# A change to a kernel

A Trainium2 kernel in raw Bass. Each change is traced through the code before it is run; then its result is given, and at the end why.

## The inputs

From the reference program:

~~~python
kernel_name = 'mk_perceiver_d1_seqx_r4_0cb857'
~~~

The reference program's inputs, by name, type and shape:

~~~text
x: float32 [128, 32, 256]
ctx_1024: float32 [128, 257, 256]
L0_xattn_Wq: float32 [256, 256]
L0_xattn_Wkv: float32 [256, 512]
L0_attn_Wq: float32 [256, 256]
L0_attn_Wk: float32 [256, 256]
L0_attn_Wv: float32 [256, 256]
L0_ffn_W1: float32 [256, 64]
L0_ffn_b1: float32 [64]
L0_ffn_W2: float32 [64, 8]
L0_ffn_b2: float32 [8]
L0_ffn_Wa: float32 [8, 256, 1024]
L0_ffn_Wb: float32 [8, 1024, 256]
~~~

## The kernel

This version passes the check below. Parts that the changes do not touch are left out, as marked.

~~~python
from contextlib import ExitStack
import concourse.bass as bass
from concourse import mybir
F32 = mybir.dt.float32
I32 = mybir.dt.int32
ALU = mybir.AluOpType
ACT = mybir.ActivationFunctionType
AX = mybir.AxisListType
ds = bass.ds
P = 128
B, T, D = 128, 32, 256
KEYS = 257
DC = D // P
GB = P // T
NG = B // GB
NR = 4
EPS = 1e-5
SCALE = 1.0 / 16.0
# ... lines 19 to 24 left out
PAD = SLOTS * T
def wait_for(eng, sem, count):
    if isinstance(count, int) and count <= 0:
        return
    eng.wait_ge(sem, count)
def wait_alone(eng, sem, count, seen):
    if isinstance(count, int) and count <= 0:
# ... lines 32 to 34 left out
def constants(nc, new, m):
    m.ident = new.sb("ident", [P, P])
    m.ones = new.sb("ones", [P, P])
    m.batch_mask = new.sb("batch_mask", [P, GB])
    m.time_mask = new.sb("time_mask", [P, T])
# ... lines 40 to 44 left out
    def build(pool):
        step = m.const_step
# ... lines 47 to 50 left out
        done(pool.memset(m.ident[:, :], 0.0))
        pool.affine_select(out=m.ident[:, :], in_=m.ident[:, :], compare_op=ALU.not_equal, fill=1.0,
# ... lines 53 to 55 left out
        done(pool.memset(m.batch_mask[:, :], 1.0))
        done(pool.affine_select(out=m.batch_mask[:, :], in_=m.batch_mask[:, :], compare_op=ALU.is_ge,
                                fill=0.0, base=0, pattern=[[-T, GB]], channel_multiplier=1))
        pool.affine_select(out=m.batch_mask[:, :], in_=m.batch_mask[:, :], compare_op=ALU.is_ge,
                           fill=0.0, base=T - 1, pattern=[[T, GB]], channel_multiplier=-1).then_inc(m.made, 1)
        done(pool.memset(m.time_mask[:, :], 0.0))
        for j in range(GB):
            last = pool.affine_select(out=m.time_mask[:, :], in_=m.time_mask[:, :], compare_op=ALU.not_equal,
                                      fill=1.0, base=-T * j, pattern=[[-1, T]], channel_multiplier=1)
            if j < GB - 1:
# ... lines 66 to 70 left out
def attention(nc, new, m, psum, x, context, w):
    sb, sem = new.sb, new.sem
    ring = lambda name, shape, n=2: [sb(f"{name}{i}", shape) for i in range(n)]
    ident, x_all, ret_q = m.ident, m.x_all, m.ret_q
    ctx_rows = ring("ctx_rows", [P, GB, 2, D], NR)
    ctx_last = ring("ctx_last", [GB, D], NR)
    ctxT = ring("ctxT", [P, GB, DC, KEYS])
    xn = ring("xn", [P, D])
    xnT = ring("xnT_a", [P, DC, P])
    qT = ring("qT", [P, DC, P])
    probs = ring("probs", [P, KEYS])
    last_p = ring("last_p", [P, GB])
    pT = ring("pT", [P, 2, P])
    last_pT = ring("last_pT", [GB, P])
    pv = ring("pv", [P, D])
    pvT = ring("pvT", [P, DC, P])
    xn2 = ring("xn2", [P, D])
    xn2T = ring("xn2T", [P, DC, P])
    ev = ring("ev", [P, T])
    vprod, var_eps = sb("vprod", [P, D]), sb("var_eps", [P, 1])
    bn6a, bn2a, rstd_a = ring("bn6a", [P, 6]), ring("bn2a", [P, 2]), ring("rstd_a", [P, 1])
    bn6b, bn2b, rstd_b = ring("bn6b", [P, 6]), ring("bn2b", [P, 2]), ring("rstd_b", [P, 1])
    mx, nmx, rowsum, rinv, vs = (ring(n, [P, 1]) for n in ("mx", "nmx", "rowsum", "rinv", "vs"))
    x_wq, x_wkv = sb("x_wq", [P, DC, D]), sb("x_wkv", [P, DC, 2 * D])
    a_wq, a_wv = sb("a_wq", [P, DC, D]), sb("a_wv", [P, DC, D])
    w_T = ring("w_T", [P, 2, D], 3)
    qk = sb("qk", [P, DC, D])
    wv_sum = sb("wv_sum", [P, D])
# ... lines 99 to 107 stand in the diff
    psU = psum[7][0:T, 0:D]
    w_in, x_first, x_rest = sem("w_in"), sem("x_first"), sem("x_rest")
    ctx_in = [sem(f"ctx_in{r}") for r in range(NR)]
    wT_done, wT_copied, w_product, w_product_copied = (
        sem(n) for n in ("wT_done", "wT_copied", "w_product", "w_product_copied"))
    seen, pool_seen = m.seen, m.pool_seen
    eps_a, eps_b = sem("eps_a"), sem("eps_b")
    st_a, ag_a, rs_a, st_b, ag_b, rs_b, mx_done, rinv_done, vs_done = (
        sem(n) for n in ("st_a", "ag_a", "rs_a", "st_b", "ag_b", "rs_b", "mx_done", "rinv_done", "vs_done"))
    xn_ready, xn_turned, xnT_ready, q_done, qT_ready = (
        sem(n) for n in ("xn_ready", "xn_turned", "xnT_ready", "q_done", "qT_ready"))
    ctx_turned = [sem(f"ctx_turned{j}") for j in range(GB)]
    ctxT_ready = [sem(f"ctxT_ready{j}") for j in range(GB)]
    last_turned, lastT_ready = sem("last_turned"), sem("lastT_ready")
    s_done, nmx_ready, p_ready, lp_ready, p_turned, pT_ready, lpT_ready = (
        sem(n) for n in ("s_done", "nmx_ready", "p_ready", "lp_ready", "p_turned", "pT_ready", "lpT_ready"))
    pv_done, pv_ready, pv_turned, pvT_ready, y_done, x2_ready = (
        sem(n) for n in ("pv_done", "pv_ready", "pv_turned", "pvT_ready", "y_done", "x2_ready"))
    xn2_ready, xn2_turned, xn2T_ready, r_done, r_copied, ev_ready, u_done = (
        sem(n) for n in ("xn2_ready", "xn2_turned", "xn2T_ready", "r_done", "r_copied", "ev_ready", "u_done"))
    m.psU = psU
    W_LOADS = 5
    X_CHUNKS = 8
    XC = NG // X_CHUNKS
    x_v = x.rearrange("(g p) d -> p g d", p=P)
    rows_v = context[:, 0:2 * P, :].rearrange("b (p c) d -> p b c d", c=2)
# ... lines 134 to 145 stand in the diff
            m.build_constants(pool)
            pool.memset(zero[:, :], 0.0).then_inc(m.made, 1)
            def rstd_of(g, ag, rs, eps_added, bn2, rstd, ready):
                wait_for(pool, ready, g - 1)
                wait_alone(pool, ag, g + 1, pool_seen)
# ... lines 151 to 157 stand in the diff
                    rstd_of(i - 2, ag_b, rs_b, eps_b, bn2b[r % 2], rstd_b[r % 2], xn2_ready)
            iterations(pool, step)
        @block.sync
        def _(sp):
            sp.dma_start(x_all[:, 0:XC * D].rearrange("p (g d) -> p g d", d=D), x_v[:, 0:XC, :]).then_inc(x_first, 16)
            for t, v in ((x_wq, w["x_wq"]), (x_wkv, w["x_wkv"]), (a_wv, w["a_wv"]), (a_wq, w["a_wq"]), (m.a_wk, w["a_wk"])):
                sp.dma_start(t[:, :, :], v.rearrange("(c p) n -> p c n", p=P)).then_inc(w_in, 16)
            def load(g, r):
                wait_for(sp, pv_done, g - (NR - 1))
                sp.dma_start(ctx_rows[r][:, :, :, :], rows_v[:, ds(g * GB, GB), :, :]).then_inc(ctx_in[r], 16)
                sp.dma_start(ctx_last[r][:, :], last_v[ds(g * GB, GB), :]).then_inc(ctx_in[r], 16)
            for g in range(NR):
                load(g, g)
            for j in range(1, X_CHUNKS):
                sp.dma_start(x_all[:, j * XC * D:(j + 1) * XC * D].rearrange("p (g d) -> p g d", d=D),
                             x_v[:, j * XC:(j + 1) * XC, :]).then_inc(x_rest, 16)
            with sp.Fori(1, NG // NR) as k:
                for r in range(NR):
                    load(k * NR + r, r)
        @block.tensor
        def _(pe):
            pe.wait_ge(m.made, m.all_made)
            pe.wait_ge(w_in, 16 * W_LOADS)
            for i, src in enumerate((x_wq, x_wkv, a_wv)):
                for kc in range(2):
                    for dc in range(DC):
                        o = kc * D + dc * P
                        last = pe.transpose(psum[i][:, o:o + P], src[:, dc, kc * P:kc * P + P], ident[:, :])
                last.then_inc(wT_done, 1)
            pe.wait_ge(wT_copied, 3)
            for dc in range(DC):
                for kc in range(2):
                    last = pe.matmul(psum[3][:, dc * D:(dc + 1) * D], w_T[0][:, kc, dc * P:(dc + 1) * P],
                                     w_T[1][:, kc, :], start=(kc == 0), stop=(kc == 1))
            last.then_inc(w_product, 1)
            for kc in range(2):
                last = pe.matmul(psum[4][:, 0:D], m.ones[:, :], w_T[2][:, kc, :], start=(kc == 0), stop=(kc == 1))
            last.then_inc(w_product, 1)
# ... lines 196 to 205 stand in the diff
                            o = dc * 2 * P + c * P
# ... lines 207 to 293 stand in the diff
            copy = lambda o, i: act.activation(o, i, ACT.Copy)
            for i in range(3):
                act.wait_ge(wT_done, i + 1)
                copy(w_T[i][:, :, :], psum[i][:, :].rearrange("p (c n) -> p c n", c=2)).then_inc(wT_copied, 1)
            act.wait_ge(w_product, 1)
            copy(qk[:, :, :], psum[3][:, :].rearrange("p (c n) -> p c n", c=DC)).then_inc(w_product_copied, 1)
            act.wait_ge(w_product, 2)
            copy(wv_sum[:, :], psum[4][:, 0:D]).then_inc(w_product_copied, 1)
            def context_copy(f, pf, j):
                wait_for(act, ctx_turned[j], f + 1)
# ... lines 304 to 350 stand in the diff
                dve.tensor_copy(ctxT[pf][:, j, :, 0:2 * P], psC[j % 2][:, :].rearrange("p (c n) -> p c n", c=DC)) \
                    .then_inc(ctxT_ready[j], 1)
            def moments(src, g, st, ag, rs, bn6, bn2):
                dve.bn_stats(bn6[:, :], src).then_inc(st, 1)
                wait_for(dve, rs, g - 1)
                wait_alone(dve, st, g + 1, seen)
                dve.bn_aggr(bn2[:, :], bn6[:, :]).then_inc(ag, 1)
            def normalise(src, g, ag, rs, bn2, rstd, dst, free, free_at, ready):
                wait_for(dve, rs, g + 1)
# ... lines 360 to 426 stand in the diff
    pairs = steps // 2
    with eng.Fori(2, pairs) as k:
        for r in range(2):
            step(k * 2 + r, r)
    for i in range(2 * pairs, steps + tail):
        step(i, i % 2)
def retention(nc, new, m, psum, kept):
    sb, sem = new.sb, new.sem
    C = 4
    NCH = NG // C
    W = C * D
    ident, x_all, ret_q, xnT = m.ident, m.x_all, m.ret_q, m.xnT
    u = sb("u", [T, D])
    uT = sb("uT", [P, DC, T])
    state = [sb(f"state{i}", [P, DC, T]) for i in range(2)]
    spread = sb("spread", [P, GB, GB, T])
    s_rows = sb("s_rows", [P, D])
    bn6 = [sb(f"bn6_{i}", [P, C, 6]) for i in range(2)]
    bn2 = [sb(f"bn2_{i}", [P, C, 2]) for i in range(2)]
    veps = sb("veps", [P, C])
# ... lines 447 to 453 left out
    psT = psum[0:2]
    psM, psRows, m.psMean = psum[2], psum[3], psum[7]
    m.psMean_v = psum[7][:, 0:DC * B].rearrange("p (c b) -> p c b", c=DC)
# ... lines 457 to 461 left out
    copied = [sem(f"r_copied{j}") for j in range(2)]
    kept_v = kept.rearrange("(g p) d -> p g d", p=P)
    with nc.Block() as block:
        @block.sync
        def _(sp):
            with sp.Fori(0, NCH) as i:
                sp.wait_ge(s["kept_ready"], i + 1)
                sp.dma_start(kept_v[:, ds(i * C, C), :],
                             x_all[:, ds(i * W, W)].rearrange("p (g d) -> p g d", d=D)).then_inc(s["stored"], 16)
            sp.wait_ge(s["stored"], 16 * NCH)
        @block.gpsimd
        def _(pool):
            for b in range(GB):
                last = pool.tensor_copy(spread[:, :, b, :], ident[:, :].rearrange("p (q i) -> p q i", q=GB))
            last.then_inc(s["consts_made"], 1)
            pool.memset(half4[:, :], -0.5).then_inc(s["consts_made"], 1)
            pool.memset(xnT[:, :, B * T:], 0.0).then_inc(s["pads"], 1)
            pool.wait_ge(s["consts_made"], 2)
            pool.wait_ge(s["rows_copied"], 1)
            def step(i, r):
                if is_in(i, 0, NCH - 1):
                    qs = ret_q[:, ds(i * W, W)].rearrange("p (g d) -> p g d", d=D)
                    pool.tensor_tensor(qs, qs, s_rows[:, :].unsqueeze(1).to_broadcast([P, C, D]), ALU.mult) \
                        .then_inc(s["q_scaled"], 1)
                if is_in(i, 1, NCH):
                    j, rj = i - 1, 1 - r
                    wait_for(pool, s["nmr_done"], i - 2)
                    wait_for(pool, s["xn_done"], i - 2)
                    wait_for(pool, s["rstd_done"], i - 1)
                    wait_alone(pool, s["ag_done"], i, m.pool_seen)
                    pool.tensor_scalar(veps[:, :], bn2[rj][:, :, 1], EPS, None, ALU.add).then_inc(s["veps_done"], 1)
                    wait_for(pool, s["veps_done"], i)
                    pool.tensor_tensor(rstd[rj][:, :], veps[:, :], half4[:, :], ALU.pow).then_inc(s["rstd_done"], 1)
                if is_in(i, 2, NCH + 1):
                    xs = x_all[:, ds((i - 2) * W, W)]
                    wait_for(pool, s["xn_done"], i - 1)
                    pool.tensor_tensor(xs, xs, xn3[r][:, :, :].rearrange("p g d -> p (g d)"), ALU.add).then_inc(s["kept_ready"], 1)
            two_deep(pool, NCH, 2, step)
        @block.vector
        def _(dve):
            dve.tensor_copy(u[:, :], m.psU).then_inc(s["u_copied"], 1)
            dve.wait_ge(s["m_done"], 1)
            mT = psM[:, 0:DC * T].rearrange("p (c t) -> p c t", c=DC)
            dve.tensor_copy(state[0][:, :, :], mT).then_inc(s["scan"], 1)
            for n, span in enumerate(SPANS):
# ... lines 507 to 509 left out
                dve.scalar_tensor_tensor(out=b[:, :, 1 + span:], in0=a[:, :, 1:T - span], scalar=GAMMA ** span,
                                         in1=a[:, :, 1 + span:], op0=ALU.mult, op1=ALU.add).then_inc(s["scan"], 1)
# ... lines 512 to 514 left out
            dve.tensor_copy(s_rows[:, :].rearrange("p (t c q) -> p q c t", c=DC, q=GB),
                            psRows[:, 0:D].rearrange("p (q c t) -> p q c t", q=GB, c=DC)).then_inc(s["rows_copied"], 1)
            def step(i, r):
                if is_in(i, 0, NCH - 1):
                    xs = x_all[:, ds(i * W, W)]
                    wait_for(dve, s["q_scaled"], i + 1)
                    dve.tensor_tensor(xs, xs, ret_q[:, ds(i * W, W)], ALU.add).then_inc(s["x3_done"], 1)
                    wait_for(dve, s["nmr_done"], i - 1)
                    wait_for(dve, s["rstd_done"], i - 1)
                    wait_alone(dve, s["x3_done"], i + 1, m.seen)
                    for g in range(C):
                        last = dve.bn_stats(bn6[r][:, g, :], x_all[:, ds(i * W + g * D, D)])
                    last.then_inc(s["st_done"], 1)
                    wait_alone(dve, s["st_done"], i + 1, m.seen)
                    for g in range(C):
                        last = dve.bn_aggr(bn2[r][:, g, :], bn6[r][:, g, :])
                    last.then_inc(s["ag_done"], 1)
                if is_in(i, 1, NCH):
                    rj = 1 - r
                    wait_for(dve, s["rstd_done"], i)
                    wait_for(dve, s["ag_done"], i)
                    wait_for(dve, s["xn_done"], i - 2)
                    dve.scalar_tensor_tensor(out=nmr[rj][:, :], in0=bn2[rj][:, :, 0], scalar=-1.0, in1=rstd[rj][:, :],
                                             op0=ALU.mult, op1=ALU.mult).then_inc(s["nmr_done"], 1)
            two_deep(dve, NCH, 1, step)
        @block.tensor
        def _(pe):
            pe.wait_ge(s["u_copied"], 1)
            for dc in range(DC):
                last = pe.transpose(psT[0][:, dc * T:(dc + 1) * T], u[:, dc * P:(dc + 1) * P], ident[0:T, 0:T])
            last.then_inc(s["u_turned"], 1)
            pe.wait_ge(s["uT_copied"], 1)
            for ec in range(DC):
                for dc in range(DC):
                    last = pe.matmul(psM[:, ec * T:(ec + 1) * T], m.a_wk[:, dc, ec * P:(ec + 1) * P], uT[:, dc, :],
# ... lines 550 to 553 left out
            for q in range(GB):
                last = pe.matmul(psRows[:, q * DC * T:(q + 1) * DC * T], spread[:, q, :, :].rearrange("p b i -> p (b i)"),
                                 final[:, :, :].rearrange("p c t -> p (c t)"), start=True, stop=True)
            last.then_inc(s["rows_done"], 1)
            def step(i, r):
                if is_in(i, 1, NCH):
                    j = 1 - r
                    for h in range(2):
                        wait_for(pe, copied[h], i - 1)
                        wait_for(pe, s["xn_done"], i)
                        for dc in range(DC):
                            for g in range(2):
                                o = (dc * 2 + g) * P
                                last = pe.transpose(psT[h][:, o:o + P], xn3[j][:, 2 * h + g, dc * P:(dc + 1) * P],
                                                    ident[:, :])
                        last.then_inc(turned[h], 1)
                    for dc in range(DC):
                        for g in range(C):
                            last = pe.matmul(m.psMean[:, ds((i - 1) * (C * GB) + dc * B + g * GB, GB)],
                                             xn3[j][:, g, dc * P:(dc + 1) * P], m.batch_mask[:, :],
                                             start=True, stop=True)
                    last.then_inc(s["mean_done"], 1)
            two_deep(pe, NCH, 1, step)
        @block.scalar
        def _(act):
            act.wait_ge(s["u_turned"], 1)
            act.activation(uT[:, :, :], psT[0][:, 0:DC * T].rearrange("p (c t) -> p c t", c=DC), ACT.Copy) \
                .then_inc(s["uT_copied"], 1)
            def step(i, r):
                if is_in(i, 1, NCH):
                    j = 1 - r
                    wait_for(act, s["nmr_done"], i)
                    wait_for(act, s["kept_ready"], i - 2)
                    wait_for(act, s["mean_done"], i - 2)
                    for g in range(C):
                        last = act.activation(xn3[j][:, g, :], x_all[:, ds((i - 1) * W + g * D, D)], ACT.Identity,
                                              bias=nmr[j][:, g:g + 1], scale=rstd[j][:, g:g + 1])
                    last.then_inc(s["xn_done"], 1)
                    for h in range(2):
                        wait_for(act, turned[h], i)
                        act.activation(xnT[:, :, ds((i - 1) * (C * P) + h * 2 * P, 2 * P)],
                                       psT[h][:, :].rearrange("p (c n) -> p c n", c=DC), ACT.Copy).then_inc(copied[h], 1)
            two_deep(act, NCH, 1, step)
def is_in(i, first, last):
    return not isinstance(i, int) or first <= i <= last
def router(nc, new, m, psum, w1, b1, w2, b2):
# ... lines 600 to 603 left out
    before = sb("before", [P, P])
# ... lines 605 to 611 left out
    mx, nmx, total, inv = (sb(n, [P, 1]) for n in ("r_mx", "r_nmx", "r_total", "r_inv"))
    ex, probs, rank, picked, share, weight = (small("r_" + n) for n in ("ex", "probs", "rank", "picked", "share", "weight"))
# ... lines 614 to 623 left out
    psH, psLg, psPos, psCnt, psW, psCol = psum[0][0:HID, 0:B], psum[1][:, 0:E], psum[2][:, 0:E], psum[3][:, 0:E], \
        psum[4][:, 0:NSLOT], psum[5][0:1, 0:NSLOT]
    loaded, made, mean_copied, h_done, hid_ready, lg_done, nmx_ready, ex_ready, picked_ready, pos_done, \
        hot_ready, wide_ready, w_done, col_done, w_copied, v = (
            sem("o_" + n) for n in ("loaded", "made", "mean_copied", "h_done", "hid_ready", "lg_done", "nmx_ready",
                                    "ex_ready", "picked_ready", "pos_done", "hot_ready", "wide_ready", "w_done",
                                    "col_done", "w_copied", "steps"))
    with nc.Block() as block:
# ... lines 632 to 638 left out
        def _(pool):
# ... lines 640 to 653 left out
            pool.iota(pad_col[:, :].rearrange("p (i s) -> p i s", s=SLOTS), pattern=[[0, TILES], [T, SLOTS]],
                      base=B * T + 1, channel_multiplier=0, **whole)
            pool.iota(batch_col[:, :], pattern=[[0, 1]], base=1, channel_multiplier=T, **whole)
# ... lines 657 to 680 left out
        def _(act):
            act.activation(mean[:, :, :], m.psMean_v, ACT.Copy, scale=1.0 / T).then_inc(mean_copied, 1)
            act.wait_ge(loaded, 64)
            act.wait_ge(h_done, 1)
            act.activation(hid[:, :], psH, ACT.Tanh, bias=b1_sb[:, :]).then_inc(hid_ready, 1)
            act.wait_ge(nmx_ready, 1)
            act.activation(ex[:, :], psLg, ACT.Exp, bias=nmx[:, :], accum_out=total[:, :]).then_inc(ex_ready, 1)
# ... lines 688 to 690 left out
        def _(dve):
# ... lines 692 to 699 left out
            done(dve.reduce_max(mx[:, :], psLg, AX.X))
            dve.tensor_scalar(nmx[:, :], mx[:, :], -1.0, None, ALU.mult).then_inc(nmx_ready, 1)
            dve.wait_ge(ex_ready, 1)
            dve.wait_ge(made, 1)
            done(dve.reciprocal(inv[:, :], total[:, :]))
            done(dve.tensor_scalar(probs[:, :], ex[:, :], inv[:, :], None, ALU.mult))
            dve.tensor_tensor(cmp[:, :, :], by_j(probs), by_e(probs), ALU.is_gt)
            done(dve.tensor_tensor(cmp2[:, :, :], by_j(probs), by_e(probs), ALU.is_equal))
            done(dve.tensor_tensor(cmp2[:, :, :], cmp2[:, :, :], lower[:, :, :], ALU.mult))
            done(dve.tensor_tensor(cmp[:, :, :], cmp[:, :, :], cmp2[:, :, :], ALU.add))
            done(dve.reduce_sum(rank[:, :], cmp[:, :, :], AX.X))
            dve.tensor_scalar(picked[:, :], rank[:, :], float(TOP), None, ALU.is_lt).then_inc(picked_ready, 1)
            dve.wait_ge(picked_ready, 1)
            done(dve.tensor_tensor(share[:, :], probs[:, :], picked[:, :], ALU.mult))
            done(dve.reduce_sum(total[:, :], share[:, :], AX.X))
            done(dve.reciprocal(inv[:, :], total[:, :]))
            done(dve.tensor_scalar(weight[:, :], share[:, :], inv[:, :], None, ALU.mult))
# ... lines 717 to 719 left out
            done(dve.reduce_sum(tiles[:, :], cmp[:, :, :], AX.X))
            done(dve.tensor_tensor(cmp[:, :, :], by_j(tiles), lower[:, :, :], ALU.mult))
# ... lines 722 to 795 left out
            def step(i, r):
                if is_in(i, -1, TILES - 2):
                    t, q = i + 1, 1 - r
                    v = registers(mybir.EngineType.Pool, t)
                    wait_for(pool, x_hi, t)
                    wait_for(pool, x_lo, t)
                    for j in range(SLOTS):
                        last = pool.tensor_copy(cols[:, :, j * T:(j + 1) * T], m.xnT[:, :, ds(v[j], T)])
                    last.then_inc(cols_ready, 1)
                    wait_for(pool, down_done[FC - 1], t - 1)
                    wait_for(pool, w_hi, 2 * t + 1)
                    pool.tensor_tensor(wa_s[q][1][:, :, :], raw_a[:, :, :], wa_s[q][0][:, :, :].bitcast(F32),
                                       ALU.subtract).then_inc(w_lo, 1)
                    wait_for(pool, w_hi, 2 * t + 2)
                    pool.tensor_tensor(wb_s[q][1][:, :, :], raw_b[:, :, :], wb_s[q][0][:, :, :].bitcast(F32),
                                       ALU.subtract).then_inc(w_lo, 1)
# ... lines 812 to 831 left out
            def step(i, r):
                for fc in range(FC):
                    if is_in(i, 0, TILES - 1):
                        wait_for(act, up_done[fc], i + 1)
                        wait_for(act, h_lo[(fc - 2) % FC], i + 1 if fc >= 2 else i)
                        act.activation(act_out[fc % 2][:, :], psH[fc % 4][:, :], ACT.Gelu_apprx_tanh) \
                            .then_inc(gelu_done[fc], 1)
                    if is_in(i, -1, TILES - 2) and 2 <= fc:
                        ready(i + 1, 1 - r, fc - 2)
# ... lines 841 to 904 left out
            def step(i, r):
                for fc in range(FC):
                    if is_in(i, 0, TILES - 1):
                        up(i, r, fc)
                        if fc >= 2:
                            down(i, r, fc - 2)
                    if is_in(i, 1, TILES) and fc < 2:
                        down(i - 1, 1 - r, FC - 2 + fc)
            run(pe, step)
def finish(nc, new, m, psum, kept, out):
# ... lines 915 to 931 left out
    with nc.Block() as block:
        @block.sync
        def _(sp):
            def step(i, r):
                wait_for(sp, added, i - (BUF - 1))
                sp.dma_start(split(base[r]), kept_v[:, ds(i * G, G), :]).then_inc(loaded[r], 16)
# ... lines 938 to 950 left out
        def _(dve):
            def step(i, r):
                wait_for(dve, loaded[r], (i - r) * (16 // BUF) + 16)
                wait_for(dve, stored[r], (i - r) * (16 // BUF))
                wait_for(dve, turned, i + 1)
                dve.tensor_tensor(res[r][:, :], psum[r][:, :], base[r][:, :], ALU.add).then_inc(added, 1)
            rounds(dve, step)
        @block.scalar
        def _(act):
            def step(i, r):
                wait_for(act, added, i + 1)
                act.dma_start(out_v[:, ds(i * G, G), :], split(res[r])).then_inc(stored[r], 16)
# ... lines 963 to 965 left out
class Room:
    def __init__(self, nc, stack, sems):
        self.nc, self.stack, self.sems = nc, stack, sems
    def sb(self, name, shape, dt=F32):
        return self.stack.enter_context(self.nc.sbuf_tensor(name, shape, dt))
    def sem(self, name):
        return self.sems.enter_context(self.nc.semaphore(name))
class Shared:
    pass
def program(nc, x, context, x_wq, x_wkv, a_wq, a_wk, a_wv, w1, b1, w2, b2, wa, wb, out):
    m = Shared()
    kept = nc.dram_tensor("kept", [B * T, D], F32, kind="Internal").ap()
    with ExitStack() as whole:
        new = Room(nc, whole, whole)
        psum = [whole.enter_context(nc.psum_tensor(f"bank{i}", [P, 512], F32)) for i in range(8)]
        constants(nc, new, m)
        m.xnT = new.sb("xnT", [P, DC, B * T + PAD])
        with ExitStack() as rows:
            held = Room(nc, rows, whole)
            m.x_all, m.ret_q = held.sb("x_all", [P, NG * D]), held.sb("ret_q", [P, NG * D])
# ... lines 986 to 1021 left out
~~~

## The check

Each version is built for the chip and then run in the instruction-level simulator with its race detector on. The run must end, and the outputs must be finite and agree with the reference within bounds. A version can fail by a data race, a semaphore race, a deadlock, NaN or inf, wrong values, a read of memory that it has not written, or a refusal by the build. The simulator fills memory that was never written with NaN and refuses most reads of bytes that still belong to an earlier tile. The race detector takes semaphore waits and drains, with what follows from them, as order. Queue order serves between TensorE's matmuls and transposes, except in the row-tile case below; on another engine it does not order a compute instruction's write after an earlier compute instruction's read, whatever the distance. It also counts as data races, when nothing orders them, two engines on one PSUM bank and 32-partition quadrant, reads included; two matmuls from different row tiles of one tiling mode into one bank and quadrant; and two Pool instructions in which different Q7 cores both read or both write the same 16 partitions, the cores being counted from each operand's start partition. A wait on an engine's compute instruction covers its earlier compute instructions. Most reads of SBUF or PSUM bytes last written under another tensor's name are refused, padding included.

## Change 1, to the kernel above

~~~diff
--- before.py
+++ after.py
@@ -99,9 +99,9 @@
     zero = sb("zero_a", [P, T])
     chunked = lambda bank, n: bank[:, 0:DC * n].rearrange("p (c n) -> p c n", c=DC)
     psC = psum[0:2]
-    psT = chunked(psum[2], P)
+    psT, psPV = chunked(psum[2], P), psum[2][:, 0:D]
     psX = chunked(psum[3], P)
-    psS, psPV = psum[4][:, 0:KEYS], psum[4][:, 0:D]
+    psS = psum[4][:, 0:KEYS]
     psP = psum[5]
     psL = psum[5][:, 3 * P:3 * P + DC * GB].rearrange("p (c b) -> p c b", c=DC)
     psY = psR = psum[6][:, 0:D]
@@ -134,12 +134,12 @@
     last_v = context[:, 2 * P, :]
     def iterations(eng, step):
         for i in range(NR):
-            step(i, i % NR, True, i >= 1, i >= 2)
+            step(i, i, True, i >= 1, i >= 2, i >= 3)
         with eng.Fori(1, NG // NR) as k:
             for r in range(NR):
-                step(k * NR + r, r, True, True, True)
-        step(NG, 0, False, True, True)
-        step(NG + 1, 1, False, False, True)
+                step(k * NR + r, r, True, True, True, True)
+        for i in range(NG, NG + 3):
+            step(i, i % NR, False, i < NG + 1, i < NG + 2, True)
     with nc.Block() as block:
         @block.gpsimd
         def _(pool):
@@ -151,7 +151,7 @@
                 pool.tensor_scalar(var_eps[:, :], bn2[:, 1:2], EPS, None, ALU.add).then_inc(eps_added, 1)
                 wait_for(pool, eps_added, g + 1)
                 pool.tensor_tensor(rstd[:, :], var_eps[:, :], m.minus_half[:, :], ALU.pow).then_inc(rs, 1)
-            def step(i, r, front, mid, back):
+            def step(i, r, front, mid, back, last_one):
                 if front:
                     rstd_of(i, ag_a, rs_a, eps_a, bn2a[r % 2], rstd_a[r % 2], xn_ready)
                 if back:
@@ -196,10 +196,8 @@
             pe.wait_ge(m.made, m.all_made + 1)
             pe.wait_ge(w_product_copied, 2)
             pe.matmul(psU, zero[:, :], wv_sum[:, :], start=True, stop=False, skip_group_check=True)
-            def turn_context(g, r, p, js):
+            def turn_context(g, r, js):
                 for j in js:
-                    if j == 0:
-                        wait_for(pe, ctx_in[r], (g - r) * (32 // NR) + 32)
                     wait_for(pe, ctxT_ready[(j + 2) % GB], g + 1 if j >= 2 else g)
                     for dc in range(DC):
                         for c in range(2):
@@ -207,87 +205,94 @@
                             last = pe.transpose(psC[j % 2][:, o:o + P], ctx_rows[r][:, j, c, dc * P:(dc + 1) * P],
                                                 ident[:, :])
                     last.then_inc(ctx_turned[j], 1)
-            def step(i, r, front, mid, back):
-                f, c, b = i, i - 1, i - 2
-                pf, pc, pb = r % 2, (r + 1) % 2, r % 2
+            def step(i, r, front, mid, back, last_one):
+                f, c, b, a = i, i - 1, i - 2, i - 3
+                even, odd = r % 2, (r + 1) % 2
                 rc = (r + NR - 1) % NR
-                if back:
-                    wait_for(pe, pv_ready, b + 1)
-                    wait_for(pe, xn2T_ready, b)
-                    for dc in range(DC):
-                        last = pe.transpose(psT[:, dc, :], pv[pb][:, dc * P:(dc + 1) * P], ident[:, :])
-                    last.then_inc(pv_turned, 1)
-                if front:
-                    turn_context(f, r, pf, (0, 1))
                 if mid:
                     for j in range(GB):
                         wait_for(pe, ctxT_ready[j], c + 1)
                     wait_for(pe, lastT_ready, c + 1)
                     wait_for(pe, qT_ready, c + 1)
-                    wait_for(pe, pv_ready, c)
+                    wait_for(pe, p_ready, c)
                     for dc in range(DC):
                         for j in range(GB):
-                            last = pe.matmul(psS[j * T:(j + 1) * T, :], qT[pc][:, dc, j * T:(j + 1) * T],
-                                             ctxT[pc][:, j, dc, :], start=(dc == 0), stop=(dc == DC - 1))
+                            last = pe.matmul(psS[j * T:(j + 1) * T, :], qT[odd][:, dc, j * T:(j + 1) * T],
+                                             ctxT[odd][:, j, dc, :], start=(dc == 0), stop=(dc == DC - 1))
                     last.then_inc(s_done, 1)
-                if back:
-                    wait_for(pe, pvT_ready, b + 1)
-                    wait_for(pe, r_copied, b)
-                    for dc in range(DC):
-                        last = pe.matmul(psY, pvT[pb][:, dc, :], x_wkv[:, dc, D:2 * D], start=(dc == 0),
-                                         stop=(dc == DC - 1))
-                    last.then_inc(y_done, 1)
                 if front:
-                    wait_for(pe, pT_ready, f - 1)
-                    wait_for(pe, lpT_ready, f - 1)
-                    turn_context(f, r, pf, (2, 3))
+                    wait_for(pe, pT_ready, c)
+                    wait_for(pe, lpT_ready, c)
+                    wait_for(pe, ctx_in[r], (f - r) * (32 // NR) + 32)
+                    wait_for(pe, ctxT_ready[2], f)
+                if last_one:
+                    wait_for(pe, xn2_ready, a + 1)
+                    wait_for(pe, pv_ready, b + 1)
+                    for dc in range(DC):
+                        last = pe.transpose(psT[:, dc, :], xn2[odd][:, dc * P:(dc + 1) * P], ident[:, :])
+                    last.then_inc(xn2_turned, 1)
+                if front:
                     for dc in range(DC):
                         last = pe.transpose(psL[:, dc, :], ctx_last[r][:, dc * P:(dc + 1) * P], ident[0:GB, 0:GB])
                     last.then_inc(last_turned, 1)
-                    wait_for(pe, xn_ready, f + 1)
-                    wait_for(pe, qT_ready, f)
-                    for dc in range(DC):
-                        last = pe.transpose(psX[:, dc, :], xn[pf][:, dc * P:(dc + 1) * P], ident[:, :])
-                    last.then_inc(xn_turned, 1)
+                    turn_context(f, r, (0, 1))
+                if last_one:
+                    wait_for(pe, xn2T_ready, a + 1)
+                    wait_for(pe, x2_ready, b)
+                    for dc in range(DC):
+                        last = pe.matmul(psR, xn2T[odd][:, dc, :], a_wq[:, dc, :], start=(dc == 0), stop=(dc == DC - 1))
+                    last.then_inc(r_done, 1)
+                if back:
+                    wait_for(pe, pv_ready, b + 1)
+                    wait_for(pe, xn2T_ready, a + 1)
+                    for dc in range(DC):
+                        last = pe.transpose(psT[:, dc, :], pv[even][:, dc * P:(dc + 1) * P], ident[:, :])
+                    last.then_inc(pv_turned, 1)
                 if mid:
                     wait_for(pe, p_ready, c + 1)
                     wait_for(pe, lp_ready, c + 1)
                     if front:
                         wait_for(pe, lastT_ready, f + 1)
                     for h in range(2):
-                        pe.transpose(psP[:, h * P:(h + 1) * P], probs[pc][:, h * P:(h + 1) * P], ident[:, :])
-                    pe.transpose(psP[0:GB, 2 * P:3 * P], last_p[pc][:, :], ident[:, :]).then_inc(p_turned, 1)
+                        pe.transpose(psP[:, h * P:(h + 1) * P], probs[odd][:, h * P:(h + 1) * P], ident[:, :])
+                    pe.transpose(psP[0:GB, 2 * P:3 * P], last_p[odd][:, :], ident[:, :]).then_inc(p_turned, 1)
+                if front:
+                    wait_for(pe, xn_ready, f + 1)
+                    wait_for(pe, qT_ready, f)
+                    for dc in range(DC):
+                        last = pe.transpose(psX[:, dc, :], xn[even][:, dc * P:(dc + 1) * P], ident[:, :])
+                    last.then_inc(xn_turned, 1)
                 if back:
-                    wait_for(pe, xn2_ready, b + 1)
-                    for dc in range(DC):
-                        last = pe.transpose(psT[:, dc, :], xn2[pb][:, dc * P:(dc + 1) * P], ident[:, :])
-                    last.then_inc(xn2_turned, 1)
+                    wait_for(pe, pvT_ready, b + 1)
+                    wait_for(pe, r_copied, a + 1)
+                    for dc in range(DC):
+                        last = pe.matmul(psY, pvT[even][:, dc, :], x_wkv[:, dc, D:2 * D], start=(dc == 0),
+                                         stop=(dc == DC - 1))
+                    last.then_inc(y_done, 1)
+                if last_one:
+                    wait_for(pe, ev_ready, a + 1)
+                    pe.matmul(psU, ev[odd][:, :], xn2[odd][:, :], start=False, stop=(isinstance(i, int) and i == NG + 2),
+                              skip_group_check=True).then_inc(u_done, 1)
                 if front:
+                    turn_context(f, r, (2, 3))
                     wait_for(pe, xnT_ready, f + 1)
                     for ec in range(DC):
                         for dc in range(DC):
-                            last = pe.matmul(psX[:, ec, :], qk[:, dc, ec * P:(ec + 1) * P], xnT[pf][:, dc, :],
+                            last = pe.matmul(psX[:, ec, :], qk[:, dc, ec * P:(ec + 1) * P], xnT[even][:, dc, :],
                                              start=(dc == 0), stop=(dc == DC - 1))
                     last.then_inc(q_done, 1)
                 if mid:
                     wait_for(pe, pT_ready, c + 1)
                     wait_for(pe, lpT_ready, c + 1)
-                    pe.matmul(psPV, last_pT[pc][:, :], ctx_last[rc][:, :], start=True, stop=False,
+                    wait_for(pe, pvT_ready, b + 1)
+                    pe.matmul(psPV, last_pT[odd][:, :], ctx_last[rc][:, :], start=True, stop=False,
                               skip_group_check=True)
                     for h in range(2):
                         for j in range(GB):
-                            last = pe.matmul(psPV[j * T:(j + 1) * T, :], pT[pc][:, h, j * T:(j + 1) * T],
+                            last = pe.matmul(psPV[j * T:(j + 1) * T, :], pT[odd][:, h, j * T:(j + 1) * T],
                                              ctx_rows[rc][:, j, h, :], start=False, stop=(h == 1),
                                              skip_group_check=True)
                     last.then_inc(pv_done, 1)
-                if back:
-                    wait_for(pe, xn2T_ready, b + 1)
-                    for dc in range(DC):
-                        last = pe.matmul(psR, xn2T[pb][:, dc, :], a_wq[:, dc, :], start=(dc == 0), stop=(dc == DC - 1))
-                    last.then_inc(r_done, 1)
-                    wait_for(pe, ev_ready, b + 1)
-                    pe.matmul(psU, ev[pb][:, :], xn2[pb][:, :], start=False, stop=(isinstance(i, int) and i == NG + 1),
-                              skip_group_check=True).then_inc(u_done, 1)
             iterations(pe, step)
         @block.scalar
         def _(act):
@@ -304,47 +309,45 @@
                 wait_for(act, s_done, f - 1)
                 copy(ctxT[pf][:, j, :, 0:2 * P], psC[j % 2][:, :].rearrange("p (c n) -> p c n", c=DC)) \
                     .then_inc(ctxT_ready[j], 1)
-            def step(i, r, front, mid, back):
-                f, c, b = i, i - 1, i - 2
-                pf, pc, pb = r % 2, (r + 1) % 2, r % 2
-                if back:
-                    wait_for(act, pv_turned, b + 1)
-                    wait_for(act, y_done, b - 1)
-                    copy(pvT[pb][:, :, :], psT).then_inc(pvT_ready, 1)
-                if front:
-                    context_copy(f, pf, 1)
+            def step(i, r, front, mid, back, last_one):
+                f, c, b, a = i, i - 1, i - 2, i - 3
+                even, odd = r % 2, (r + 1) % 2
+                if last_one:
+                    wait_for(act, xn2_turned, a + 1)
+                    wait_for(act, r_done, a)
+                    copy(xn2T[odd][:, :, :], psT).then_inc(xn2T_ready, 1)
                 if mid:
                     wait_for(act, nmx_ready, c + 1)
                     wait_for(act, p_turned, c - 1)
                     wait_for(act, lp_ready, c - 1)
-                    act.activation(probs[pc][:, :], psS, ACT.Exp, bias=nmx[pc][:, :], scale=SCALE,
-                                   accum_out=rowsum[pc][:, :]).then_inc(p_ready, 1)
+                    act.activation(probs[odd][:, :], psS, ACT.Exp, bias=nmx[odd][:, :], scale=SCALE,
+                                   accum_out=rowsum[odd][:, :]).then_inc(p_ready, 1)
                 if front:
-                    context_copy(f, pf, 3)
+                    context_copy(f, even, 1)
+                if last_one:
+                    wait_for(act, r_done, a + 1)
+                    copy(ret_q[:, ds(a * D, D)], psR).then_inc(r_copied, 1)
+                if back:
+                    wait_for(act, pv_turned, b + 1)
+                    wait_for(act, y_done, b - 1)
+                    copy(pvT[even][:, :, :], psT).then_inc(pvT_ready, 1)
+                if front:
                     wait_for(act, xn_turned, f + 1)
                     wait_for(act, q_done, f - 1)
-                    copy(xnT[pf][:, :, :], psX).then_inc(xnT_ready, 1)
-                if back:
-                    wait_for(act, xn2_turned, b + 1)
-                    wait_for(act, r_done, b - 1)
-                    copy(xn2T[pb][:, :, :], psT).then_inc(xn2T_ready, 1)
-                if front:
+                    copy(xnT[even][:, :, :], psX).then_inc(xnT_ready, 1)
+                    context_copy(f, even, 3)
                     wait_for(act, q_done, f + 1)
                     wait_for(act, s_done, f - 1)
-                    copy(qT[pf][:, :, :], psX).then_inc(qT_ready, 1)
+                    copy(qT[even][:, :, :], psX).then_inc(qT_ready, 1)
                 if mid:
                     wait_for(act, pv_done, c + 1)
                     wait_for(act, pv_turned, c - 1)
-                    copy(pv[pc][:, :], psPV).then_inc(pv_ready, 1)
-                if back:
-                    wait_for(act, r_done, b + 1)
-                    copy(ret_q[:, ds(b * D, D)], psR).then_inc(r_copied, 1)
+                    copy(pv[odd][:, :], psPV).then_inc(pv_ready, 1)
             iterations(act, step)
         @block.vector
         def _(dve):
             dve.wait_ge(m.made, m.all_made)
             dve.wait_ge(w_product_copied, 2)
-            dve.wait_ge(x_first, 16)
             def context_copy(f, pf, j):
                 wait_for(dve, ctx_turned[j], f + 1)
                 wait_for(dve, s_done, f - 1)
@@ -360,67 +363,66 @@
                 wait_for(dve, ag, g + 1)
                 wait_for(dve, free, free_at)
                 dve.tensor_scalar(dst, src, bn2[:, 0:1], rstd[:, :], ALU.subtract, ALU.mult).then_inc(ready, 1)
-            def step(i, r, front, mid, back):
-                f, c, b = i, i - 1, i - 2
-                pf, pc, pb = r % 2, (r + 1) % 2, r % 2
+            def step(i, r, front, mid, back, last_one):
+                f, c, b, a = i, i - 1, i - 2, i - 3
+                even, odd = r % 2, (r + 1) % 2
+                if isinstance(i, int) and i == 0:
+                    dve.wait_ge(x_first, 16)
+                if isinstance(i, int) and i == NR - 1:
+                    dve.wait_ge(x_rest, 16 * (X_CHUNKS - 1))
                 if front:
-                    context_copy(f, pf, 0)
-                    moments(x_all[:, ds(f * D, D)], f, st_a, ag_a, rs_a, bn6a[pf], bn2a[pf])
+                    moments(x_all[:, ds(f * D, D)], f, st_a, ag_a, rs_a, bn6a[even], bn2a[even])
                 if mid:
                     wait_for(dve, s_done, c + 1)
-                    dve.reduce_max(mx[pc][:, :], psS, AX.X).then_inc(mx_done, 1)
+                    dve.reduce_max(mx[odd][:, :], psS, AX.X).then_inc(mx_done, 1)
                     wait_for(dve, mx_done, c + 1)
                     wait_for(dve, p_ready, c - 1)
-                    dve.tensor_scalar(nmx[pc][:, :], mx[pc][:, :], -SCALE, None, ALU.mult).then_inc(nmx_ready, 1)
+                    dve.tensor_scalar(nmx[odd][:, :], mx[odd][:, :], -SCALE, None, ALU.mult).then_inc(nmx_ready, 1)
                 if front:
-                    normalise(x_all[:, ds(f * D, D)], f, ag_a, rs_a, bn2a[pf], rstd_a[pf],
-                              xn[pf][:, :], xn_turned, f - 1, xn_ready)
+                    wait_for(dve, last_turned, f + 1)
+                    wait_for(dve, s_done, f - 1)
+                    dve.tensor_copy(ctxT[even][:, :, :, 2 * P:KEYS].rearrange("p b c o -> p c (b o)"), psL) \
+                        .then_inc(lastT_ready, 1)
+                    context_copy(f, even, 0)
+                if last_one:
+                    wait_for(dve, xn2_ready, a + 1)
+                    dve.tensor_tensor_reduce(out=vprod[:, :], in0=xn2[odd][:, :], in1=wv_sum[:, :], scale=1.0,
+                                             scalar=0.0, op0=ALU.mult, op1=ALU.add,
+                                             accum_out=vs[odd][:, :]).then_inc(vs_done, 1)
+                if mid:
+                    wait_for(dve, p_ready, c + 1)
+                    wait_for(dve, p_turned, c - 1)
+                    dve.tensor_scalar(last_p[odd][:, :], m.batch_mask[:, :], probs[odd][:, 2 * P:KEYS], None,
+                                      ALU.mult).then_inc(lp_ready, 1)
+                    dve.reciprocal(rinv[odd][:, :], rowsum[odd][:, :]).then_inc(rinv_done, 1)
+                if front:
+                    normalise(x_all[:, ds(f * D, D)], f, ag_a, rs_a, bn2a[even], rstd_a[even],
+                              xn[even][:, :], xn_turned, f - 1, xn_ready)
+                if mid:
+                    wait_for(dve, p_turned, c + 1)
+                    wait_for(dve, pv_done, c - 1)
+                    dve.tensor_copy(pT[odd][:, :, :], psP[:, 0:2 * P].rearrange("p (c n) -> p c n", c=2)) \
+                        .then_inc(pT_ready, 1)
+                    dve.tensor_copy(last_pT[odd][:, :], psP[0:GB, 2 * P:3 * P]).then_inc(lpT_ready, 1)
+                if last_one:
+                    wait_for(dve, vs_done, a + 1)
+                    wait_for(dve, u_done, a)
+                    dve.tensor_scalar(ev[odd][:, :], m.time_mask[:, :], vs[odd][:, :], None, ALU.mult) \
+                        .then_inc(ev_ready, 1)
                 if back:
                     wait_for(dve, y_done, b + 1)
                     wait_for(dve, rinv_done, b + 1)
                     xs = x_all[:, ds(b * D, D)]
-                    dve.scalar_tensor_tensor(out=xs, in0=psY, scalar=rinv[pb][:, :], in1=xs, op0=ALU.mult,
+                    dve.scalar_tensor_tensor(out=xs, in0=psY, scalar=rinv[even][:, :], in1=xs, op0=ALU.mult,
                                              op1=ALU.add).then_inc(x2_ready, 1)
                     wait_alone(dve, x2_ready, b + 1, seen)
-                    moments(x_all[:, ds(b * D, D)], b, st_b, ag_b, rs_b, bn6b[pb], bn2b[pb])
+                    moments(x_all[:, ds(b * D, D)], b, st_b, ag_b, rs_b, bn6b[even], bn2b[even])
                 if front:
-                    context_copy(f, pf, 2)
-                    wait_for(dve, last_turned, f + 1)
-                    dve.tensor_copy(ctxT[pf][:, :, :, 2 * P:KEYS].rearrange("p b c o -> p c (b o)"), psL) \
-                        .then_inc(lastT_ready, 1)
+                    context_copy(f, even, 2)
                 if back:
-                    normalise(x_all[:, ds(b * D, D)], b, ag_b, rs_b, bn2b[pb], rstd_b[pb],
-                              xn2[pb][:, :], u_done, b - 1, xn2_ready)
-                if mid:
-                    wait_for(dve, p_ready, c + 1)
-                    wait_for(dve, p_turned, c - 1)
-                    dve.tensor_scalar(last_p[pc][:, :], m.batch_mask[:, :], probs[pc][:, 2 * P:KEYS], None,
-                                      ALU.mult).then_inc(lp_ready, 1)
-                    dve.reciprocal(rinv[pc][:, :], rowsum[pc][:, :]).then_inc(rinv_done, 1)
-                if back:
-                    wait_for(dve, xn2_ready, b + 1)
-                    dve.tensor_tensor_reduce(out=vprod[:, :], in0=xn2[pb][:, :], in1=wv_sum[:, :], scale=1.0,
-                                             scalar=0.0, op0=ALU.mult, op1=ALU.add,
-                                             accum_out=vs[pb][:, :]).then_inc(vs_done, 1)
-                if mid:
-                    wait_for(dve, p_turned, c + 1)
-                    wait_for(dve, pv_done, c - 1)
-                    dve.tensor_copy(pT[pc][:, :, :], psP[:, 0:2 * P].rearrange("p (c n) -> p c n", c=2)) \
-                        .then_inc(pT_ready, 1)
-                    dve.tensor_copy(last_pT[pc][:, :], psP[0:GB, 2 * P:3 * P]).then_inc(lpT_ready, 1)
-                if back:
-                    wait_for(dve, vs_done, b + 1)
-                    wait_for(dve, u_done, b - 1)
-                    dve.tensor_scalar(ev[pb][:, :], m.time_mask[:, :], vs[pb][:, :], None, ALU.mult) \
-                        .then_inc(ev_ready, 1)
-            for i in range(NR):
-                step(i, i % NR, True, i >= 1, i >= 2)
-            dve.wait_ge(x_rest, 16 * (X_CHUNKS - 1))
-            with dve.Fori(1, NG // NR) as k:
-                for r in range(NR):
-                    step(k * NR + r, r, True, True, True)
-            step(NG, 0, False, True, True)
-            step(NG + 1, 1, False, False, True)
+                    normalise(x_all[:, ds(b * D, D)], b, ag_b, rs_b, bn2b[even], rstd_b[even],
+                              xn2[even][:, :], u_done, b - 1, xn2_ready)
+            iterations(dve, step)
 def two_deep(eng, steps, tail, step):
     for i in range(4):
         step(i, i % 2)
~~~

### Trace

1. Hunks in order.
- PSUM map: `psPV` moves from `psum[4]` to `psum[2][:, 0:D]`, sharing bank 2 with `psT`. `psS` keeps bank 4.
- `iterations`: a sixth argument, the flag `last_one`. The prologue passes `i >= 3`, and the tail becomes `for i in range(NG, NG + 3)`.
- Pool `step`: signature only.
- PE: `turn_context` loses its `ctx_in` wait, and the whole step is reordered. Stage `a = i - 3` holds the xn2 transpose, R and U. Waits on `pv_ready`, `p_ready`, `xn2T_ready`, `x2_ready`, `r_copied` and `pvT_ready` change.
- ACT: reordered, with the xn2T and ret_q copies moved to stage `a`.
- DVE: reordered, with vprod and ev at stage `a`. The `x_first` and `x_rest` waits move inside `step`, which now runs through `iterations`.

2. Constants and flags. GB = 128 // 32 = 4 and NG = 128 // 4 = 32. Prologue i = 0..3, loop k = 1..7 giving i = 4..31, tail i = 32, 33, 34. In the tail: i=32 has mid, back and last_one; i=33 has back and last_one (`i < NG + 1` is false); i=34 has last_one only. Each stage therefore runs 32 times: front i=0..31, mid i=1..32, back i=2..33, last i=3..34. Slots: `odd` is the parity of both c and a, `even` that of f and b, and r = `i % NR` with NR even keeps this true in the tail. The indexing holds.

3. Bank 2, a middle trip i=10 (c=9, b=8, a=7). Could three writers meet a reader? xn2(7) is transposed after `wait_for(pe, pv_ready, b + 1)` = 9, so ACT has copied pv(8) out. pv(8) is transposed after `xn2T_ready` 8. PV(9) is written after `wait_for(pe, pvT_ready, b + 1)` = 9. Every reader of bank 2 is ACT and each is awaited, so there is no collision in the steady state.

4. Other banks.
- Bank 4: S(c) waits `p_ready` c, and that Exp waited on `nmx_ready`, hence on reduce_max.
- Bank 5: the psL write waits `pT_ready` and `lpT_ready` c, and the psP write waits `lastT_ready` f+1. At i=32 without front, step 31's PV had already waited `pT_ready` 31.
- Bank 6: R(a) waits `x2_ready` b, covering the DVE read of Y(a). Y(b) waits `r_copied` a+1.
- Bank 3: `qT_ready` f, then `xnT_ready` f+1.
- Banks 0 and 1: `ctxT_ready[(j + 2) % GB]`.
All are ordered.

5. Does a middle trip lock up? PE S(c) → DVE max, nmx → ACT Exp. PE xn2 transpose, psL, contexts 0,1 → DVE lastT, ctx 0; ACT xn2T, ctx 1. PE R → ACT ret_q copy; PE pv transpose → ACT pvT. DVE last_p → PE p transposes → DVE pT, ev. DVE xn → PE xn transpose → ACT xnT. PE Y, U, contexts 2,3 → DVE x2, ctx 2; ACT ctx 3. PE q → ACT qT; PE PV → ACT pv. Each wait between PE, ACT and DVE looks at something earlier in this chain or in an earlier trip. No cycle.

6. SBUF reuse on one engine. bn2 is rewritten after the `st` wait, which covers earlier DVE reads. Pool's single `var_eps`: the b use needs `ag_b`, issued after DVE's normalise waited `rs_a`; the next a use needs `ag_a`, issued after the b normalise waited `rs_b`. `rowsum[odd]` is overwritten by Exp(c) after `nmx_ready` c+1, a DVE instruction later than reciprocal(c-2). `xn2[even]` waits `u_done` b-1, and the vprod read is covered by `vs_done`. These hold.

7. Removed waits. `ctx_in` reappears before psL and `turn_context`, with the same count `(f - r) * (32 // NR) + 32`. `x_rest` is now awaited at i=3; its DMAs are issued before sync's loop, after loads 0..3 whose `pv_done` counts are at most 0, so nothing holds them. `x_first` sits at i=0. Closed by those lines.

8. First trips. At i=1, `pvT_ready` b+1 = 0 is skipped by `count <= 0`. At i=3, a=0: `xn2_ready` 1 comes from DVE's back at i=2, and `pv_ready` 2 from ACT mid at i=2. These start.

9. Tail: which waits outlive their producers? Under `last_one` PE waits `xn2_ready` a+1, `pv_ready` b+1, `xn2T_ready` a+1, `x2_ready` b and `ev_ready` a+1. At i=33: b=31, so `pv_ready` 32, produced by ACT at i=32. At i=34: a=31, b=32. `xn2_ready` 32 and `x2_ready` 32 both reach their totals of 32. But `wait_for(pe, pv_ready, b + 1)` asks for 33.

10. Who increments `pv_ready`? Only `copy(pv[odd][:, :], psPV).then_inc(pv_ready, 1)`, under `if mid:`, and mid runs for c=0..31: 32 increments of 1. `wait_for` skips only a count of 0 or less, so a real `wait_ge` of 33 is issued. The wait stands under `if last_one:` with no test of `back`, and i=34 is such a step. PE never passes it: the last xn2 transpose is not issued, `xn2_turned` stays at 31, ACT's `wait_for(act, xn2_turned, a + 1)` for 32 hangs, and `u_done` never reaches 32. DVE can still compute ev(31) and then has no more work in this block, so no engine can supply the missing increment.

11. Remaining places. `r_copied` a+1 and `pvT_ready` b+1 sit under back or mid and stay within their totals. ACT's `r_done` a at i=34 is 31, which is met. U's `stop` at `i == NG + 2` matches the last trip. The moved operands are legal: TensorE writes PSUM and ScalarE reads it, as before.

12. Weighing. The bank 2 sharing and the reordering appear ordered, and no race or unwritten read was found on the way to the tail. The one fault is certain on every schedule: at i=34 TensorE waits for the 33rd increment of a semaphore that gets 32. The forecast is a hang at the end of the attention block.

Verdict before the run: it deadlocks (chance of passing: 3 in 100).

### Result

The version deadlocked.

~~~text
DeadlockException: Deadlock detected!
simulate(): machine quiescent with 9 timeline(s) still parked — deadlock:
  The program has branches, so an instruction said to be still to come may never run.
  Core 0: PE is stuck at I-1012 (Matmult, kernel.py:232): pv_ready (Sem149) is 32 and must be >= 33. Everything found on this core that adds to it has run; ACT I-1264 (Activation, kernel.py:299) is the last in program order.
  Core 0: ACT is stuck at I-1274 (EventSemaphore, just before kernel.py:299): xn2_turned (Sem155) is 31 and must be >= 32. PE I-1013 (Matmult, kernel.py:232) would add 1, but comes 1 instruction after I-1012, where PE is stuck.
  Core 0: PL is stuck at I-1736 (EventSemaphore, just before kernel.py:477): barrier_Pool_Activation_PE_DVE_SP_gather (Sem96) is 2 and must be >= 4. ACT I-1727 (Drain, just before kernel.py:582) would add 1, but comes 4 instructions after I-1274, where ACT is stuck; 17 more instructions would add to it.
  Core 0: SP is stuck at I-1734 (EventSemaphore): barrier_Pool_Activation_PE_DVE_SP_release (Sem97) is 0 and must be >= 1. PL I-1737 (EventSemaphore, just before kernel.py:477) would add 4, but comes 1 instruction after I-1736, where PL is stuck; 4 more instructions would add to it.
  Core 0: DVE is stuck at I-1732 (EventSemaphore, just before kernel.py:504): barrier_Pool_Activation_PE_DVE_SP_release (Sem97) is 0 and must be >= 1. PL I-1737 (EventSemaphore, just before k
~~~

## Trying a fix

Steps 9 and 10 of the trace found this fault. PE's I-1012 is the xn2 transpose of i = 34, whose `pv_ready` count `b + 1` is 33 against 32. ACT's I-1274 wants `xn2_turned` 32 and has 31. The barrier lines follow from those two, and the message is cut in DVE's line.

~~~diff
--- before.py
+++ after.py
@@ -228,5 +228,6 @@
                 if last_one:
                     wait_for(pe, xn2_ready, a + 1)
-                    wait_for(pe, pv_ready, b + 1)
+                    if back:
+                        wait_for(pe, pv_ready, b + 1)
                     for dc in range(DC):
                         last = pe.transpose(psT[:, dc, :], xn2[odd][:, dc * P:(dc + 1) * P], ident[:, :])
~~~

Only i = 34 loses the wait, and no pv(32) exists for it to guard. The last use of bank 2 there is pv(31), and Y(31) at i = 33 already waited `pvT_ready` 32, so ACT has finished reading. The other tail counts, `x2_ready`, `xn2T_ready` and `ev_ready`, reach 32. The remaining risk is a race or wrong value in the reordered steps that the hang hid; the recount of banks and slots shows none. Chance of passing: 90 in 100.

The patched version passed the check.

The pass confirms that the wait at i = 34 was the only fault that this check finds in the changed version; the patched version was not run on a chip. The patch cures the fault: `back` is true on every other step with `last_one`, so i = 3 to 33 keep the wait, and i = 34 loses one that had nothing to guard. It gives up no overlap and no part of the change.

## Why change 1 failed

The deciding rule is arithmetic in the code: a wait for at least a count above the total of a semaphore's increments never passes. Before the change, the wait on `pv_ready` with `b + 1` stood under `if back:`, where b stops at 31, so it never asked for more than 32. A chip would hang too; the Trainium skill's page "Debugging Trainium Hangs" lists unsatisfiable semaphore waits among the causes of hangs (not run).

The trace in hindsight. The forecast was right, by the right cause. Steps 9 and 10 decided it, and both hold; they rest on printed lines only. The first run also bears out that the first and middle trips do not lock up, since TensorE got to the last trip. The pass of the patched version supports, in the simulator, what the trace closed on bank 2, the reordering and the SBUF reuse. The trace named no second fault, and none showed. Step 6 took `wait_alone`, whose body is partly left out, to be a real wait; the pass agrees with that reading but does not print the body.

To carry over. When a pipeline gains a stage and a longer tail, evaluate every wait that still runs on each tail trip, and compare its count with the total increments of its producer, above all where the count uses another stage's index, as `b + 1` did under `last_one`.
